# A change to a kernel

A Trainium2 kernel in raw Bass. Each change is traced through the code before it is run; then its result is given, and at the end why.

## The inputs

From the reference program:

~~~python
kernel_name = 'mk_adaln_attn_ffn_d2_seqx_r8_b4e510'
~~~

The reference program's inputs, by name, type and shape:

~~~text
x: float32 [4, 256, 256]
fside_BxSxS_0: float32 [4, 256, 256]
cond_512: float32 [4, 64]
L0_cond_w: float32 [256]
L0_cond_u: float32 [256]
L0_attn_Wq: float32 [256, 256]
L0_attn_bq: float32 [256]
L0_attn_Wk: float32 [256, 256]
L0_attn_bk: float32 [256]
L0_attn_Wv: float32 [256, 256]
L0_attn_bv: float32 [256]
L0_attn_Wo: float32 [256, 256]
L0_attn_bo: float32 [256]
L0_cond2_w: float32 [256]
L0_cond2_u: float32 [256]
L0_ffn_weight: bfloat16 [256, 256]
L1_cond_w: float32 [256]
L1_cond_u: float32 [256]
L1_attn_w_project: float32 [768, 256]
L1_attn_w_out: float32 [256, 256]
L1_cond2_w: float32 [256]
L1_cond2_u: float32 [256]
L1_ffn_wg_router: float32 [32, 256]
L1_ffn_w_gate: float32 [32, 256, 176]
L1_ffn_w_up: float32 [32, 256, 176]
L1_ffn_w_down: float32 [32, 176, 256]
L1_ffn_ws_gate: float32 [256, 352]
L1_ffn_ws_up: float32 [256, 352]
L1_ffn_ws_down: float32 [352, 256]
~~~

## The kernel

This version passes the check below. Parts that the changes do not touch are left out, as marked.

~~~python
from contextlib import ExitStack
import concourse.bass as bass
from concourse import mybir
P = 128
F32 = mybir.dt.float32
F32R = mybir.dt.float32r
BF16 = mybir.dt.bfloat16
I32 = mybir.dt.int32
U32 = mybir.dt.uint32
ACT = mybir.ActivationFunctionType
ALU = mybir.AluOpType
AX = mybir.AxisListType
B, T, C, TD = 4, 256, 256, 64
TOK = B * T
NC = C // P
NT = TOK // P
HEADS, HD = 16, 16
SLOT = 32
HPT = P // SLOT
QUADS = HEADS // HPT
# ... lines 21 to 23 left out
E, TOPK, F, FS = 32, 6, 176, 352
CAP = 2 * (TOK * TOPK // E)
CT = CAP // P
GT = T // P
GROUPS = NT // GT
ROWS = E * CAP
# ... lines 30 to 34 left out
LEFT = C
WEIGHTS = C + 1
RW = C + 1 + E
# ... lines 38 to 43 left out
def build(nc, A, out):
    ctx = ExitStack()
    with ctx:
        def sb(name, shape, dt=F32):
            return ctx.enter_context(nc.sbuf_tensor(name, shape, dt))
# ... lines 49 to 51 left out
        def sem(name):
            if name not in sems:
                sems[name] = ctx.enter_context(nc.semaphore(name))
            return sems[name]
        x = sb("x", [P, NC, TOK])
        side = sb("side", [P, NC, TOK])
        c_all = sb("c_all", [P, NC, TOK])
# ... lines 59 to 72 left out
        ident = sb("ident", [P, P])
# ... lines 74 to 94 left out
        S = ps("S", [P, HPT, 512])
        TB = ps("TB", [P, 2, 512])
        PJ = ps("PJ", [P, 512])
        OB = ps("OB", [P, 512])
# ... lines 99 to 108 left out
        x8 = sb("x8", [P, NC, TOK], BF16)
        y8 = sb("y8", [P, NC, TOK], BF16)
        w_router = sb("w_router", [P, NC, E])
        ws_gu = sb("ws_gu", [P, NC, 2, FS])
        ws_d = sb("ws_d", [P, FST, C])
        tri_b = sb("tri_b", [P, P], BF16)
        ones_b = sb("ones_b", [P, P], BF16)
        expert_of = sb("expert_of", [P, E])
        logit_max = sb("logit_max", [P, NT])
        logit = sb("logit", [P, NT, E])
        score = sb("score", [P, NT, E])
        score_sum = sb("score_sum", [P, 2, NT])
        top_w = sb("top_w", [P, NT, 8])
        top_e = sb("top_e", [P, NT, 8], U32)
        top_ef = sb("top_ef", [P, NT, 8])
        w_sum = sb("w_sum", [P, 2, NT])
        mask_b = sb("mask_b", [P, NT, E], BF16)
        place = sb("place", [P, NT, TOPK])
        valid = sb("valid", [P, NT, TOPK])
        slot = sb("slot", [P, 3, NT, TOPK])
        slot_i = sb("slot_i", [P, NT, TOPK], U32)
        left = sb("left", [P, NT])
        mask = sb("mask", [P, NT, E])
# ... lines 132 to 137 stand in the diff
        prob = sb_early("prob", [P, 2, HPT, 3 * P])
        eu = sb_early("eu", [P, 2, 2, NC, T])
        fwd = sb_early("fwd", [P, 2, NC, T])
# ... lines 141 to 155 stand in the diff
            n = 1
            for d in shape:
                n *= d
            names = "abcd"[:len(shape)]
            return flat[:, lo:lo + n].rearrange(f"p ({' '.join(names)}) -> p {' '.join(names)}",
                                                **dict(zip(names, shape)))
# ... lines 162 to 168 stand in the diff
        wd = over(x8m, 0, RINGE, 2, C)
        sil = over(ek, 3072, 2, CAP)
        ye_sb = over(sig, 0, 2, CT, C)
        xe_rows = nc.dram_tensor("xe_rows", [ROWS, RW], F32).ap()
        odd_out = nc.dram_tensor("odd_out", [TOK, C], F32).ap()
        block = ctx.enter_context(nc.Block())
        SPL = T // P
        HALVES = ((0, slice(0, P)), (1, slice(P, 3 * P)))
        def ratio_of(L, b, u):
            r = 2 * b + u // 2
            n = (2, 2 * B + 2)[L] + r
            i, bb = (((0, 2), (0, 3), (1, 0), (1, 1), (1, 2), (1, 3), (2, 0), None),
                     ((2, 2), (2, 3), (3, 0), (3, 1), (3, 2), (3, 3), None, None))[L][r] or (None, None)
# ... lines 182 to 188 stand in the diff
            return ap.bitcast(F32R)
        def tok(b):
            return bass.ds(b * T, T)
# ... lines 192 to 200 left out
        def _(eng):
            eng.dma_start(vec[:, :], A["vec"]).then_inc(sem("vec_in"), 16)
            eng.dma_start(cond[:, :, :], A["cond"].rearrange("(o b) t -> o b t", o=1).broadcast_to([P, B, TD])).then_inc(sem("cond_in"), 16)
# ... lines 204 to 207 left out
            eng.dma_start(ident[:, :], A["ident"]).then_inc(sem("const_in"), 16)
# ... lines 209 to 213 left out
            for n, t in (("w_router", w_router), ("ws_gu", ws_gu), ("ws_d", ws_d), ("tri", tri_b), ("ones", ones_b),
                         ("expert_of", expert_of), ("left", left)):
                eng.dma_start(t[tuple([slice(None)] * len(t.shape))], A[n]).then_inc(sem("moe_in"), 16)
# ... lines 217 to 239 left out
            eng.wait_ge(sem("c3_made"), B)
            for j in range(RINGE):
                load_weights(j, j, True)
            eng.wait_ge(sem("scattered"), 16 * NT * TOPK)
# ... lines 244 to 255 left out
        def _(eng):
# ... lines 257 to 278 left out
            for t in range(NT):
                eng.wait_ge(sem("weights_made"), t // GT + 1)
                eng.wait_ge(sem("slots_made"), t // GT + 1)
                eng.wait_ge(sem("x_tok_made"), t + 1)
# ... lines 283 to 286 left out
            def add(e, j, g):
# ... lines 288 to 291 left out
                for t in range(CT):
                    eng.indirect_dma_start((out, odd_out)[j % 2], bass.IndirectOffsetOnAxis(y_token[:, j, t:t + 1], 0),
                                           ye_sb[:, j % 2, t, :], None, bounds_check=TOK - 1, oob_is_err=False,
                                           compute_op=ALU.add).then_inc(sem(f"added_{j % 2}"), 16)
# ... lines 296 to 304 left out
            eng.dma_start(out.rearrange("(p r) c -> p (r c)", p=P), odd_out.rearrange("(p r) c -> p (r c)", p=P),
                          max_dma_last_dim=4096, accum_op=ALU.add).then_inc(sem("merged"), 16)
        @block.scalar
        def _(eng):
# ... lines 309 to 314 left out
            eng.activation(ew[:, :], vec[:, V_W:V_W + CONDS * NC], ACT.Exp).then_inc(sem("ew_made"), 1)
            eng.wait_ge(sem("ew_made"), 1)
            eng.activation(dw[:, :], ew[:, :], ACT.Exp, scale=-1.0).then_inc(sem("dw_made"), 1)
            eng.wait_ge(sem("k_capped"), 1)
            eng.activation(ek[:, 0, 0, :, :], ek[:, 1, 0, :, :], ACT.Exp).then_inc(sem("k_exp"), 1)
# ... lines 320 to 332 left out
            def inverse(n):
# ... lines 334 to 336 left out
                eng.activation(rden[:, 1, :, :], rden[:, 1, :, :], ACT.Exp, scale=-1.0).then_inc(sem("den_inv"), 1)
# ... lines 338 to 343 left out
            eng.activation(den_cap[:, :, :], neg_ln_q[:, :, :], ACT.Exp, scale=-1.0).then_inc(sem("ln_q"), 1)
# ... lines 345 to 347 left out
            eng.activation(ek[:, 0, 1:, :, :], ek[:, 1, 1:, :, :], ACT.Exp).then_inc(sem("k_exp"), 1)
# ... lines 349 to 351 left out
            def exps(L, v):
# ... lines 353 to 355 left out
                eng.activation(prob[:, v % 2, :, :], S[:, :, 0:3 * P], ACT.Exp).then_inc(sem(f"exp_{L}"), 1)
            def neg_out(L, v):
# ... lines 358 to 360 left out
                eng.activation(neg_rows[:, v % 2, :], TB[:, 0, 0:T], ACT.Copy).then_inc(sem(f"neg_out_{L}"), 1)
            def totals_inverse(L, b, c):
                eng.wait_ge(sem(f"pv_{L}"), b * QUADS + 2 * c + 2)
                eng.activation(den_o[:, 0, :], TB[:, 1, 0:T], ACT.Ln).then_inc(sem("total_ln"), 1)
                eng.wait_ge(sem("total_ln"), NC * (B * L + b) + c + 1)
                eng.activation(den_o[:, 0, :], den_o[:, 0, :], ACT.Exp, scale=-1.0).then_inc(sem("total_inv"), 1)
# ... lines 367 to 373 left out
            def q_out(L, b):
                eng.wait_ge(sem(f"q_mm_{L}"), b + 1)
                eng.wait_ge(sem("bq_masked"), 1)
                if b >= 2:
                    eng.wait_ge(sem(f"turned_score_{L}"), QUADS * (b - 1))
# ... lines 379 to 386 left out
            def k_out(L, b):
                src = OB if b == 0 else PJ
                eng.wait_ge(sem(f"k_mm_{L}"), b + 1)
                if b >= 2:
                    eng.wait_ge(sem(f"turned_score_{L}"), QUADS * (b - 1))
# ... lines 392 to 395 left out
            def v_out(L, b):
                eng.wait_ge(sem(f"v_mm_{L}"), b + 1)
                eng.wait_ge(sem("v_zeroed"), 1)
                if b >= 2:
                    eng.wait_ge(sem(f"pv_{L}"), QUADS * (b - 1))
                for par in range(2):
                    ins = eng.activation(v_sb[:, b % 2, :, par::2, par * HD:(par + 1) * HD],
                                         PJ[:, :].rearrange("p (t h d) -> p t h d", t=SPL, h=HEADS)[:, :, par::2, :],
                                         ACT.Copy)
                ins.then_inc(sem(f"v_out_{L}"), 1)
# ... lines 406 to 411 stand in the diff
                inverse((1, 2 * B + 1)[L])
                v_out(L, 0)
                neg_out(L, 0)
                for b in range(B):
# ... lines 416 to 421 stand in the diff
                            bonus_exp(i, bb, n, buf)
                        if u == 0 and b:
# ... lines 424 to 436 left out
                            q_out(L, b + 1)
                        if b < B - 1 and u == 1:
# ... lines 439 to 444 stand in the diff
                            eng.preload_act_table_set("natural_log_exp_and_others")
                totals_inverse(L, B - 1, 1)
                o_out(L, B - 1, 1)
                if L == 0:
                    sigmoid_x(L, B - 2)
# ... lines 450 to 459 left out
            for b in range(B + 1):
                if b < B:
                    eng.wait_ge(sem("lin8_mm"), b + 1)
                    eng.activation(y8[:, :, tok(b)], S[:, b, :].rearrange("p (c t) -> p c t", c=NC), ACT.Copy,
                                   scale=scale_ab[:, 0:1]).then_inc(sem("y8_made"), 1)
                if b:
                    sigmoid_x(8, b - 1)
            eng.preload_act_table_set("natural_log_exp_and_others")
# ... lines 468 to 482 stand in the diff
                if n >= 2:
                    eng.wait_ge(sem("shared_h"), n - 1)
                eng.activation(sg[rows, n % 2, :], S[rows, n % 2 * 2, :], ACT.Silu).then_inc(sem("shared_silu"), 1)
                if n % FST == FST - 1:
                    for t in range(n // FST * 4, n // FST * 4 + 4):
                        eng.wait_ge(sem("base_mm"), t + 1)
                        eng.activation(base[:, t, :], TB[:, t % 2, 0:C], ACT.Copy).then_inc(sem("base_made"), 1)
            def silu(e, j, first):
# ... lines 491 to 493 left out
                eng.activation(sil[:, j % 2, :], S[:, 0, 0:CAP], ACT.Silu).then_inc(sem("silu_made"), 1)
                eng.activation(sg[FH:, j % 2, 0:CAP], S[0:FH, 2, 0:CAP], ACT.Silu).then_inc(sem("silu_made"), 1)
            def rows_high(e, j):
                for k in range(NC):
                    eng.wait_ge(sem("x_turned"), NC * e + k + 1)
                    eng.activation(fast(xgT[:, j % 2, HI, k, :]), TB[:, k, 0:CAP], ACT.Copy).then_inc(sem("x_hi"), 1)
# ... lines 500 to 523 left out
        def _(eng):
# ... lines 525 to 590 left out
            def turned_scores(L, v):
                b, u = v // QUADS, v % QUADS
                eng.wait_ge(sem(f"max_{L}"), min(v + 2, B * QUADS))
                eng.wait_ge(sem(f"neg_out_{L}"), v + 1)
                for kt, (q_cols, cols) in enumerate(((slice(0, T), slice(0, T)), (slice(P, T), slice(T, 3 * P)))):
# ... lines 596 to 599 left out
                    for i in range(HPT):
                        rows = slice(i * SLOT, (i + 1) * SLOT)
                        eng.matmul(S[:, i, cols], pick[rows, :], neg_rows[rows, v % 2, q_cols], start=False, stop=False,
                                   skip_group_check=True)
                mask_diagonals(1).then_inc(sem(f"turned_score_{L}"), 1)
            def neg_mm(L, v):
# ... lines 606 to 611 stand in the diff
                ins.then_inc(sem(f"neg_mm_{L}"), 1)
            def pv(L, v):
                b, u = v // QUADS, v % QUADS
# ... lines 615 to 621 left out
                for dst, w in ((OB, None), (TB[:, 1, :], ones_p)):
                    for half, q_cols, p_cols in ((0, slice(0, T), slice(0, T)), (1, slice(P, T), slice(T, 3 * P))):
                        for i in range(HPT):
                            head = HEADS // NC * c + 2 * i + par
                            lhs = ones_p[:, par, :] if w is not None else v_sb[:, b % 2, half, head, :]
# ... lines 627 to 632 stand in the diff
                    q_mm(0, 0)
# ... lines 634 to 641 left out
                for b in range(B):
                    for u in range(QUADS):
# ... lines 644 to 655 left out
                        if b and u == 2:
# ... lines 657 to 663 stand in the diff
            for b in range(B):
# ... lines 665 to 668 left out
                for c in range(NC):
                    for k in range(NC):
                        ins = eng.matmul(S[:, b, c * T:(c + 1) * T], w8[:, k, c * P:(c + 1) * P], x8[:, k, tok(b)],
# ... lines 672 to 710 stand in the diff
                if n >= 2:
                    eng.wait_ge(sem("shared_h"), n - 1)
                for gu in range(2):
                    for k in range(NC):
                        ins = eng.matmul(S[0:rows, n % 2 * 2 + gu, :], ws_gu[:, k, gu, f * P:f * P + rows],
                                         c_all[:, k, h * 512:(h + 1) * 512], start=k == 0, stop=k == NC - 1)
                ins.then_inc(sem("shared_mm"), 1)
            def shared_out(h):
                for t in range(4 * h, 4 * h + 4):
                    if t >= 2:
                        eng.wait_ge(sem("base_made"), t - 1)
                    else:
                        eng.wait_ge(sem("x_tok_made"), NT)
                    for k in range(NC):
                        eng.matmul(TB[:, t % 2, k * P:(k + 1) * P], x[:, k, t * P:(t + 1) * P], ident[:, :],
                                   start=k == 0, stop=False, skip_group_check=True)
                    eng.wait_ge(sem("shared_h"), FST * (h + 1))
                    for f in range(FST):
                        rows = min(P, FS - f * P)
# ... lines 730 to 742 stand in the diff
                shared_in(n)
            shared_out(1)
            def turn_rows(e, j, g, first):
                eng.wait_ge(sem(f"xg_in{j % RINGE}"), 16 * (g + 1))
                for k in range(NC):
                    if first:
                        eng.wait_ge(sem("base_made"), NT)
# ... lines 750 to 797 left out
        def _(eng):
            eng.wait_ge(sem("cond_in"), 16)
            eng.tensor_reduce(tf[:, :], cond[:, :, :], AX.X, ALU.add).then_inc(sem("tf_sum"), 1)
# ... lines 801 to 804 left out
            eng.tensor_scalar(half_tf[:, :], tf[:, :], 0.5, 0.5, ALU.mult, ALU.add).then_inc(sem("tf_parts"), 1)
            eng.tensor_scalar(neg_out_tf[:, :], tf[:, :], -0.2 * DEN_SCALE, -0.8 * DEN_SCALE, ALU.mult, ALU.add).then_inc(sem("tf_parts"), 1)
# ... lines 807 to 812 left out
            eng.tensor_scalar(decay_p[:, :, :], decay[:, :, :], 1.0, None, ALU.add).then_inc(sem("decay_parts"), 1)
            eng.tensor_scalar(decay_m[:, :, :], decay[:, :, :], -1.0, 1.0, ALU.mult, ALU.add).then_inc(sem("decay_parts"), 1)
# ... lines 815 to 819 left out
            eng.reciprocal(inv_q[:, :, :], decay_qg[:, :, :]).then_inc(sem("inv_q"), 1)
# ... lines 821 to 827 left out
            def scan_forward(i, b, n, buf, kv):
                if kv == 0:
                    eng.wait_ge(sem("decay_spread"), n + 1)
                eng.tensor_tensor_scan(flat(fwd[:, kv, :, :]), decay_t[:, buf, 0:NC * T], ek_of(kv, b), 0.0,
                                       ALU.mult, ALU.add).then_inc(sem("forward"), 1)
# ... lines 833 to 835 left out
            def scan_backward(n, buf, kv):
# ... lines 837 to 839 left out
                eng.tensor_tensor_scan(flat(both[:, kv, :, :])[:, ::-1], decay_t[:, buf, NC * T:0:-1],
                                       flat(fwd[:, kv, :, :])[:, ::-1], 0.0,
                                       ALU.mult, ALU.add).then_inc(sem("backward"), 1)
# ... lines 843 to 883 left out
            def apply(dst, i, b, done, sigmoid, nsig, nratio):
                eng.wait_ge(sem(sigmoid), nsig)
                eng.wait_ge(sem("ratio_made"), nratio)
                eng.scalar_tensor_tensor(dst, sig[:, :, tok(b)], neg_out_tf[:, bass.ds(b, 1)],
                                         ratio_at(i, b), ALU.mult, ALU.mult).then_inc(sem(done), 1)
# ... lines 889 to 923 left out
            def condition_input(L, i, b, n, ngate, sigmoid, nsig):
# ... lines 925 to 933 left out
                gate(b, n, sigmoid, nsig)
# ... lines 935 to 941 stand in the diff
                                      apply_absolute_value=True).then_inc(sem("amax_x"), 1)
# ... lines 943 to 950 left out
            def scale_o(L, b, c):
                chunk = NC * (B * L + b) + c
                eng.wait_ge(sem("total_inv"), chunk + 1)
                eng.tensor_tensor(den_o[:, 1, :], TB[:, 1, 0:T], den_o[:, 0, :], ALU.mult).then_inc(sem("total_refined"), 1)
                eng.wait_ge(sem("total_refined"), 2 * chunk + 1)
                eng.scalar_tensor_tensor(den_o[:, 1, :], den_o[:, 1, :], 2.0, den_o[:, 0, :], ALU.subtract, ALU.mult)\
                   .then_inc(sem("total_refined"), 1)
                eng.wait_ge(sem("total_refined"), 2 * chunk + 2)
                if chunk:
                    eng.wait_ge(sem(f"o_out_{L}"), NC * b + c) if NC * b + c else eng.wait_ge(sem("o_out_0"), NC * B)
                eng.tensor_tensor(o_neg[:, :], OB[:, 0:T], den_o[:, 1, :], ALU.mult).then_inc(sem("o_scaled"), 1)
            def residual(L, b):
                eng.wait_ge(sem(f"y_mm_{L}"), b + 1)
                for c in range(NC):
                    bias = vec[:, V_BO + c:V_BO + c + 1] if L == 0 else 0.0
                    ins = eng.scalar_tensor_tensor(x[:, c, tok(b)], PJ[:, c * T:(c + 1) * T], bias,
                                                   x[:, c, tok(b)], ALU.add, ALU.add)
                ins.then_inc(sem(f"x_res_{L}"), 1)
            def quantise(dst, v, m, name, count):
# ... lines 970 to 974 left out
                eng.tensor_tensor(v, v, m, ALU.add).then_inc(sem(name), 1)
                eng.wait_ge(sem(name), count + 3)
                eng.tensor_tensor(dst, v, m, ALU.subtract).then_inc(sem(name + "_done"), 1)
            def quantise_rows(b):
# ... lines 979 to 982 left out
                eng.scalar_tensor_tensor(w, m, 1.5 * 2.0 ** -6, w, ALU.max, ALU.add).then_inc(sem("x8q"), 1)
# ... lines 984 to 986 left out
            def scale_of(j, gsem):
# ... lines 988 to 991 left out
                eng.reciprocal(inv8[:, j:j + 1], scale8[:, j:j + 1]).then_inc(sem("inv8"), 1)
                eng.wait_ge(sem("inv8"), 2 - j)
            def quantise_weight():
                scale_of(1, "gmax_w")
# ... lines 996 to 1001 stand in the diff
                    quantise_weight()
                for b in range(B):
                    for u in range(QUADS):
                        if b * QUADS + u + 1 < B * QUADS:
                            maxima(L, b * QUADS + u + 1)
# ... lines 1007 to 1018 left out
                        if ratio_now:
# ... lines 1020 to 1022 left out
                            else:
# ... lines 1024 to 1027 left out
                                if i == 2 * L and bb:
                                    gate(bb, n, *(("sig_made", 1), ("sig_8", bb + 1))[L])
# ... lines 1030 to 1043 stand in the diff
            scale_of(0, "gmax_all")
            eng.tensor_scalar(inv_low[:, :], inv8[:, 0:1], STEP8, None, ALU.mult).then_inc(sem("inv_low"), 1)
# ... lines 1046 to 1049 left out
            def residual_8(b):
                eng.wait_ge(sem("y8_made"), b + 1)
                eng.tensor_tensor(x[:, :, tok(b)], x[:, :, tok(b)], y8[:, :, tok(b)], ALU.add).then_inc(sem("x_res_8"), 1)
            for b in range(B):
# ... lines 1054 to 1057 left out
                if b == 2:
                    apply(cst[:, 0, :, :], 2, 0, "c_ready_1", "sig_8", 1, 2 * B + 1)
# ... lines 1060 to 1144 stand in the diff
                if n >= FST:
                    eng.wait_ge(sem("base_mm"), 4)
                eng.tensor_tensor(hs[rows, n % FST, :], sg[rows, n % 2, :], S[rows, n % 2 * 2 + 1, :], ALU.mult)\
                   .then_inc(sem("shared_h"), 1)
            def weights_split(e, j, g):
# ... lines 1150 to 1154 left out
                eng.tensor_tensor(fast(wgu_s[:, j % 2, LO, :, :]), wgu[:, j, :, :], wgu_s[:, j % 2, HI, :, :],
                                  ALU.subtract).then_inc(sem("wgu_low"), 1)
# ... lines 1157 to 1201 left out
def layout(inputs):
# ... lines 1203 to 1213 left out
    for at, n in ((V_BQ, "L0_attn_bq"), (V_BK, "L0_attn_bk"), (V_BO, "L0_attn_bo"), (V_BV, "L0_attn_bv")):
# ... lines 1215 to 1245 left out
    a["expert_of"] = np.tile(np.arange(E, dtype=np.float32), (P, 1))
# ... lines 1247 to 1259 left out
~~~

## The check

Each version is built for the chip and then run in the instruction-level simulator with its race detector on. The run must end, and the outputs must be finite and agree with the reference within bounds. A version can fail by a data race, a semaphore race, a deadlock, NaN or inf, wrong values, a read of memory that it has not written, or a refusal by the build. The simulator fills memory that was never written with NaN and refuses most reads of bytes that still belong to an earlier tile. The race detector takes semaphore waits and drains, with what follows from them, as order. Queue order serves between TensorE's matmuls and transposes, except in the row-tile case below; on another engine it does not order a compute instruction's write after an earlier compute instruction's read, whatever the distance. It also counts as data races, when nothing orders them, two engines on one PSUM bank and 32-partition quadrant, reads included; two matmuls from different row tiles of one tiling mode into one bank and quadrant; and two Pool instructions in which different Q7 cores both read or both write the same 16 partitions, the cores being counted from each operand's start partition. A wait on an engine's compute instruction covers its earlier compute instructions. Most reads of SBUF or PSUM bytes last written under another tensor's name are refused, padding included.

## Change 1, to the kernel above

~~~diff
--- before.py
+++ after.py
@@ -132,6 +132,7 @@
         y_weight = sb("y_weight", [P, RINGE, CT])
         y_token = sb("y_token", [P, RINGE, CT], U32)
         sg = sb("sg", [P, 2, 512])
+        x_tok = sb("x_tok", [P, NT, RW])
         early = ExitStack()
         def sb_early(name, shape, dt=F32):
             return early.enter_context(nc.sbuf_tensor(name, shape, dt))
@@ -141,15 +142,11 @@
         both = sb_early("both", [P, 2, NC, T])
         nd = sb_early("nd", [P, 2, NC, T])
         rden = sb_early("rden", [P, 2, NC, T])
-        wq = [sb_early(f"wq{l}", [P, NC, C]) for l in range(2)]
-        wk = [sb_early(f"wk{l}", [P, NC, C]) for l in range(2)]
-        wv = [sb_early(f"wv{l}", [P, NC, C]) for l in range(2)]
-        wo = [sb_early(f"wo{l}", [P, NC, C]) for l in range(2)]
+        w1 = [sb_early(f"{n}1", [P, NC, C]) for n in ("wq", "wk", "wv", "wo")]
         early.close()
         wgu_s = sb("wgu_s", [P, 2, 2, NC, GU])
         xgT = sb("xgT", [P, 2, 2, NC, CAP])
         hidden_f = sb("hidden_f", [P, 2, 2, CAP])
-        x_tok = sb("x_tok", [P, NT, RW])
         def over(t, lo, *shape):
             names = "abcd"[:len(t.shape) - 1]
             flat = t[tuple([slice(None)] * len(t.shape))].rearrange(f"p {' '.join(names)} -> p ({' '.join(names)})")
@@ -162,7 +159,7 @@
         w8f = over(c_all, 0, NC, C)
         w8m = over(c_all, NC * C, NC, C)
         x_low = over(prob, 0, NC, TOK)
-        chosen = over(prob, 0, NT, TOPK, E)
+        wq, wk, wv, wo = ((over(x_tok, i * NC * C, NC, C), w1[i]) for i in range(4))
         base = over(side, 0, NT, C)
         xg = over(ratio, 0, RINGE, CT, RW)
         wgu = over(ek, 0, RINGE, NC, GU)
@@ -182,7 +179,18 @@
             return None if i is None else (i, bb, n, n % 2)
         Q_MIN, DEN_SCALE = 2.0 ** -33, 2.0 ** -24
         STEP8 = 2.0 ** -20
-        SCORING, PLACING = 13, 6
+        SCORING, PLACING, EARLY = 13, 6, 2
+        def chosen_at(lo, hi):
+            half = (x8, y8)[lo // (NT // 2)][:, :, :].rearrange("p c t -> p (c t)").bitcast(F32)
+            first = lo - lo % (NT // 2)
+            return half[:, (lo - first) * TOPK * E:(hi - first) * TOPK * E].rearrange("p (t k e) -> p t k e", k=TOPK, e=E)
+        def logits_at(t):
+            return TB[:, 0, t % GT * E:(t % GT + 1) * E] if t < EARLY * GT else PJ[:, t * E:(t + 1) * E]
+        def rows_at(t):
+            return TB[:, 0, t % GT * C:(t % GT + 1) * C] if t < EARLY * GT else TB[:, t % 2, 0:C]
+        def places_at(lo, hi):
+            at, first = (TB[:, 0, :], lo - lo % GT) if lo < EARLY * GT else (OB, 0)
+            return at[:, (lo - first) * E:(hi - first) * E]
         def settle(eng, who):
             eng.sem_inc(sem(f"settled_{who}"), 1)
         def fast(ap):
@@ -406,6 +414,13 @@
             def sigmoid_x(L, b):
                 eng.wait_ge(sem(f"x_res_{L}"), b + 1)
                 eng.activation(sig[:, :, tok(b)], x[:, :, tok(b)], ACT.Sigmoid).then_inc(sem(f"sig_{L}"), 1)
+            def score_exp(q):
+                tiles = slice(q * GT, (q + 1) * GT)
+                eng.wait_ge(sem("logit_made"), q + 1)
+                eng.activation(score[:, tiles, :], logit[:, tiles, :], ACT.Exp).then_inc(sem("score_exp"), 1)
+            def row_out(t):
+                eng.wait_ge(sem("x_tok_mm"), (t // GT + 1) * GT if t < EARLY * GT else t + 1)
+                eng.activation(x_tok[:, t, 0:C], rows_at(t), ACT.Copy).then_inc(sem("x_tok_made"), 1)
             def attention(L):
                 k_out(L, 0)
                 q_out(L, 0)
@@ -416,6 +431,9 @@
                     for u in range(QUADS):
                         v = b * QUADS + u
                         ratio_now = ratio_of(L, b, u)
+                        if L and b >= B - 2 and u == 3:
+                            for t in range(GT):
+                                row_out((b - B + 2) * GT + t)
                         if ratio_now and u % 2 == 0:
                             i, bb, n, buf = ratio_now
                             spread_decay(i, bb, n, buf)
@@ -439,6 +457,11 @@
                             k_out(L, b + 1)
                         if b < B - 1 and u == 3:
                             v_out(L, b + 1)
+                        if L and (b, u) in ((B - 3, 3), (B - 2, 3)):
+                            sigmoid_x(1, b - B + 3)
+                            eng.preload_act_table_set("natural_log_exp_and_others")
+                        if L and b >= B - 2 and u == 2:
+                            score_exp(b - B + 2)
                         if L == 0 and b == B - 1 and u == 1:
                             for done in range(B - 2):
                                 sigmoid_x(L, done)
@@ -468,15 +491,12 @@
             spread_decay(2, 1, 2 * B + 1, 1)
             bonus_exp(2, 1, 2 * B + 1, 1)
             attention(1)
-            for b in range(B):
+            for b in range(EARLY, B):
                 sigmoid_x(1, b)
-            for q in range(GROUPS):
-                tiles = slice(q * GT, (q + 1) * GT)
-                eng.wait_ge(sem("logit_made"), q + 1)
-                eng.activation(score[:, tiles, :], logit[:, tiles, :], ACT.Exp).then_inc(sem("score_exp"), 1)
+            for q in range(EARLY, GROUPS):
+                score_exp(q)
                 for t in range(q * GT, (q + 1) * GT):
-                    eng.wait_ge(sem("x_tok_mm"), t + 1)
-                    eng.activation(x_tok[:, t, 0:C], TB[:, t % 2, 0:C], ACT.Copy).then_inc(sem("x_tok_made"), 1)
+                    row_out(t)
             for n in range(TOK // 512 * FST):
                 rows = slice(0, min(P, FS - n % FST * P))
                 eng.wait_ge(sem("shared_mm"), n + 1)
@@ -606,6 +626,12 @@
                 eng.wait_ge(sem(f"max_{L}"), v + 1)
                 if v:
                     eng.wait_ge(sem(f"neg_out_{L}"), v)
+                if L and v in (QUADS * (B - 2) + 3, QUADS * (B - 1) + 3):
+                    eng.wait_ge(sem("logit_made"), v // QUADS - B + 3)
+                if L and v == QUADS * (B - 1):
+                    eng.wait_ge(sem("x_tok_made"), GT)
+                if L and v == QUADS * (B - 1) + 2:
+                    eng.wait_ge(sem("placing"), 1)
                 for st in range(T // P):
                     ins = eng.matmul(TB[:, 0, st * P:(st + 1) * P], negmax[:, v % 2, st, :, :].rearrange("p i s -> p (i s)"),
                                      ident[:, :], start=True, stop=True)
@@ -627,6 +653,45 @@
                             ins = eng.matmul(dst[i * SLOT:(i + 1) * SLOT, q_cols], lhs, prob[:, v % 2, i, p_cols],
                                              start=half == 0 and par == 0, stop=half == 1 and par == 1)
                 ins.then_inc(sem(f"pv_{L}"), 1)
+            def logits(q):
+                eng.wait_ge(sem("c3_made"), q + 1)
+                if q < EARLY:
+                    eng.wait_ge(sem("neg_out_1"), QUADS * (q + 2) + 3)
+                if q == EARLY:
+                    eng.wait_ge(sem("x_res_1"), B)
+                for t in range(q * GT, (q + 1) * GT):
+                    for k in range(NC):
+                        ins = eng.matmul(logits_at(t), c_all[:, k, t * P:(t + 1) * P], w_router[:, k, :],
+                                         start=k == 0, stop=k == NC - 1)
+                ins.then_inc(sem("logit_mm"), 1)
+            def turn_tokens(t):
+                if t < EARLY * GT:
+                    eng.wait_ge(sem("logit_made"), t // GT + 1)
+                    eng.wait_ge(sem("neg_out_1"), QUADS * (t // GT + 2) + 4)
+                else:
+                    eng.wait_ge(sem("x_tok_made"), t - 1)
+                    eng.wait_ge(sem("placing"), PLACING * (EARLY - 1) + 1)
+                for k in range(NC):
+                    ins = eng.transpose(rows_at(t)[:, k * P:(k + 1) * P], c_all[:, k, t * P:(t + 1) * P], ident[:, :])
+                ins.then_inc(sem("x_tok_mm"), 1)
+            def places(q):
+                eng.wait_ge(sem("mask_made"), q + 1)
+                if q < EARLY:
+                    eng.wait_ge(sem("x_tok_made"), (q + 1) * GT)
+                    eng.wait_ge(sem("neg_out_1"), min(QUADS * (q + 3) + 2, B * QUADS))
+                else:
+                    eng.wait_ge(sem("placing"), PLACING * (q - 1) + 1)
+                t = q * GT
+                eng.matmul(places_at(t, t + GT), tri_b[:, :], mask_b[:, t:t + GT, :].rearrange("p t e -> p (t e)"),
+                           start=True, stop=False)
+                for before in range(t):
+                    eng.matmul(places_at(t, t + GT), ones_b[:, :], mask_b[:, before:before + 1, :].broadcast_to([P, GT, E]),
+                               start=False, stop=False)
+                for n in range(1, GT):
+                    ins = eng.matmul(places_at(t + n, t + GT), ones_b[:, :],
+                                     mask_b[:, t + n - 1:t + n, :].broadcast_to([P, GT - n, E]), start=False,
+                                     stop=n == GT - 1)
+                ins.then_inc(sem("place_mm"), 1)
             def attention(L):
                 if L == 0:
                     k_mm(0, 0)
@@ -657,7 +722,17 @@
                             y_mm(L, b - 1)
                         if b < B - 1 and u == 3:
                             v_mm(L, b + 1)
+                        if L and b >= B - 2 and u == 1:
+                            eng.wait_ge(sem("moe_in"), 112)
+                            logits(b - B + 2)
+                        if L and b >= B - 2 and u == 2:
+                            turn_tokens((b - B + 2) * GT)
+                            turn_tokens((b - B + 2) * GT + 1)
+                        if L and (b, u) == (B - 1, 0):
+                            places(0)
                 pv(L, B * QUADS - 1)
+                if L:
+                    places(1)
                 y_mm(L, B - 1)
             attention(0)
             eng.wait_ge(sem("w8q_done"), 1)
@@ -672,39 +747,6 @@
                                          start=k == 0, stop=k == NC - 1)
                 ins.then_inc(sem("lin8_mm"), 1)
             attention(1)
-            eng.wait_ge(sem("moe_in"), 112)
-            def logits(q):
-                eng.wait_ge(sem("c3_made"), q + 1)
-                if q:
-                    eng.wait_ge(sem("logit_made"), q)
-                else:
-                    eng.wait_ge(sem("x_res_1"), B)
-                for t in range(q * GT, (q + 1) * GT):
-                    for k in range(NC):
-                        ins = eng.matmul(PJ[:, t * E:(t + 1) * E], c_all[:, k, t * P:(t + 1) * P], w_router[:, k, :],
-                                         start=k == 0, stop=k == NC - 1)
-                ins.then_inc(sem("logit_mm"), 1)
-                for t in range(q * GT, (q + 1) * GT):
-                    if t >= 2:
-                        eng.wait_ge(sem("x_tok_made"), t - 1)
-                    for k in range(NC):
-                        ins = eng.transpose(TB[:, t % 2, k * P:(k + 1) * P], c_all[:, k, t * P:(t + 1) * P], ident[:, :])
-                    ins.then_inc(sem("x_tok_mm"), 1)
-            def places(q):
-                eng.wait_ge(sem("mask_made"), q + 1)
-                if q:
-                    eng.wait_ge(sem("placing"), PLACING * (q - 1) + 1)
-                t, cols = q * GT, slice(q * GT * E, (q + 1) * GT * E)
-                eng.matmul(OB[:, cols], tri_b[:, :], mask_b[:, t:t + GT, :].rearrange("p t e -> p (t e)"),
-                           start=True, stop=False)
-                for before in range(t):
-                    eng.matmul(OB[:, cols], ones_b[:, :], mask_b[:, before:before + 1, :].broadcast_to([P, GT, E]),
-                               start=False, stop=False)
-                for n in range(1, GT):
-                    ins = eng.matmul(OB[:, (t + n) * E:(t + GT) * E], ones_b[:, :],
-                                     mask_b[:, t + n - 1:t + n, :].broadcast_to([P, GT - n, E]), start=False,
-                                     stop=n == GT - 1)
-                ins.then_inc(sem("place_mm"), 1)
             def shared_in(n):
                 h, f = n // FST, n % FST
                 rows = min(P, FS - f * P)
@@ -730,13 +772,13 @@
                         ins = eng.matmul(TB[:, t % 2, 0:C], hs[0:rows, f, (t - 4 * h) * P:(t - 4 * h + 1) * P],
                                          ws_d[0:rows, f, :], start=False, stop=f == FST - 1, skip_group_check=True)
                     ins.then_inc(sem("base_mm"), 1)
-            logits(0)
-            for q in range(1, GROUPS):
+            for q in range(EARLY, GROUPS):
                 logits(q)
-                places(q - 1)
-            shared_in(0)
-            places(GROUPS - 1)
-            shared_in(1)
+                for t in range(q * GT, (q + 1) * GT):
+                    turn_tokens(t)
+                shared_in(q - EARLY)
+            places(2)
+            places(3)
             shared_in(2)
             shared_out(0)
             for n in range(FST, 2 * FST):
@@ -935,7 +977,7 @@
                 next_input(L, b, n, ngate)
             condition_input(0, 0, 1, 1, 2, "sig_made", 1)
             def condition(L, b):
-                apply(c_all[:, :, tok(b)], 1 + 2 * L, b, ("c8_made", "c3_made")[L], f"sig_{L}", b + 1, 2 * B * (L + 1))
+                apply(c_all[:, :, tok(b)], 1 + 2 * L, b, ("c8_made", "c3_made")[L], f"sig_{L}", b + 1, 3 * B + 1 + b if L else 2 * B)
                 if L == 0:
                     eng.wait_ge(sem("c8_made"), b + 1)
                     eng.tensor_reduce(amax_x[:, 0, b:b + 1], c_all[:, :, tok(b)], AX.XY, ALU.max,
@@ -996,6 +1038,84 @@
                 eng.tensor_scalar(w8f[:, :, :], w8raw[:, :, :], inv8[:, 1:2], None, ALU.mult).then_inc(sem("w8q"), 1)
                 eng.wait_ge(sem("w8q"), 1)
                 quantise(w8[:, :, :], w8f[:, :, :], w8m[:, :, :], "w8q", 1)
+            def along(v, n):
+                return v.rearrange("p (t o) -> p t o", o=1).broadcast_to([P, GT, n])
+            def by_expert(q):
+                at = TB[:, 0, 0:GT * E] if q < EARLY else PJ[:, q * GT * E:(q + 1) * GT * E]
+                return at.rearrange("p (t e) -> p t e", t=GT)
+            def subtract_max(q):
+                at, g = SCORING * q, slice(q * GT, (q + 1) * GT)
+                eng.wait_ge(sem("logit_mm"), q + 1)
+                eng.tensor_reduce(logit_max[:, g], by_expert(q), AX.X, ALU.max).then_inc(sem("scoring"), 1)
+                eng.wait_ge(sem("scoring"), at + 1)
+                eng.tensor_tensor(logit[:, g, :], by_expert(q), along(logit_max[:, g], E), ALU.subtract)\
+                   .then_inc(sem("logit_made"), 1)
+            def choose(q):
+                tiles, at = range(q * GT, (q + 1) * GT), SCORING * q
+                g = slice(q * GT, (q + 1) * GT)
+                eng.wait_ge(sem("score_exp"), q + 1)
+                eng.tensor_reduce(score_sum[:, 0, g], score[:, g, :], AX.X, ALU.add).then_inc(sem("scoring"), 1)
+                eng.wait_ge(sem("scoring"), at + 2)
+                eng.reciprocal(score_sum[:, 1, g], score_sum[:, 0, g]).then_inc(sem("scoring"), 1)
+                eng.wait_ge(sem("scoring"), at + 3)
+                eng.tensor_tensor(score[:, g, :], score[:, g, :], along(score_sum[:, 1, g], E), ALU.mult)\
+                   .then_inc(sem("scoring"), 1)
+                eng.wait_ge(sem("scoring"), at + 4)
+                for t in tiles:
+                    ins = eng.max(top_w[:, t, :], score[:, t, :])
+                ins.then_inc(sem("scoring"), 1)
+                eng.wait_ge(sem("scoring"), at + 5)
+                for t in tiles:
+                    ins = eng.max_index(top_e[:, t, :], top_w[:, t, :], score[:, t, :])
+                ins.then_inc(sem("scoring"), 1)
+                eng.wait_ge(sem("scoring"), at + 6)
+                eng.tensor_copy(top_ef[:, g, :], top_e[:, g, :]).then_inc(sem("scoring"), 1)
+                eng.wait_ge(sem("scoring"), at + 7)
+                for t in tiles:
+                    ins = eng.tensor_tensor(chosen_at(t, t + 1)[:, 0],
+                                            expert_of[:, :].rearrange("p (o e) -> p o e", o=1).broadcast_to([P, TOPK, E]),
+                                            top_ef[:, t, 0:TOPK].rearrange("p (k o) -> p k o", o=1)
+                                            .broadcast_to([P, TOPK, E]), ALU.is_equal)
+                ins.then_inc(sem("scoring"), 1)
+                eng.wait_ge(sem("scoring"), at + 8)
+                eng.tensor_reduce(mask[:, g, :], chosen_at(q * GT, (q + 1) * GT).rearrange("p t k e -> p t e k"), AX.X, ALU.add)\
+                   .then_inc(sem("scoring"), 1)
+                eng.wait_ge(sem("scoring"), at + 9)
+                eng.tensor_copy(mask_b[:, g, :], mask[:, g, :]).then_inc(sem("mask_made"), 1)
+                eng.tensor_reduce(w_sum[:, 0, g], top_w[:, g, 0:TOPK], AX.X, ALU.add).then_inc(sem("scoring"), 1)
+                eng.wait_ge(sem("scoring"), at + 10)
+                eng.tensor_scalar(w_sum[:, 1, g], w_sum[:, 0, g], 1e-20, None, ALU.add).then_inc(sem("scoring"), 1)
+                eng.wait_ge(sem("scoring"), at + 11)
+                eng.reciprocal(w_sum[:, 0, g], w_sum[:, 1, g]).then_inc(sem("scoring"), 1)
+                eng.wait_ge(sem("scoring"), at + 12)
+                eng.tensor_tensor(mask[:, g, :], mask[:, g, :], along(w_sum[:, 0, g], E), ALU.mult)\
+                   .then_inc(sem("scoring"), 1)
+                eng.wait_ge(sem("scoring"), at + SCORING)
+                eng.tensor_copy(x_tok[:, g, LEFT:LEFT + 1], left[:, g].rearrange("p (t o) -> p t o", o=1))
+                eng.tensor_tensor(x_tok[:, g, WEIGHTS:WEIGHTS + E], mask[:, g, :], score[:, g, :], ALU.mult)\
+                   .then_inc(sem("weights_made"), 1)
+            def place_group(q):
+                g, at = slice(q * GT, (q + 1) * GT), PLACING * q
+                eng.wait_ge(sem("place_mm"), q + 1)
+                for t in range(q * GT, (q + 1) * GT):
+                    ins = eng.tensor_tensor(chosen_at(t, t + 1)[:, 0], chosen_at(t, t + 1)[:, 0],
+                                            places_at(t, t + 1).rearrange("p (o e) -> p o e", o=1)
+                                            .broadcast_to([P, TOPK, E]), ALU.mult)
+                ins.then_inc(sem("placing"), 1)
+                eng.wait_ge(sem("placing"), at + 1)
+                eng.tensor_reduce(place[:, g, :], chosen_at(q * GT, (q + 1) * GT), AX.X, ALU.add).then_inc(sem("placing"), 1)
+                eng.wait_ge(sem("placing"), at + 2)
+                eng.tensor_scalar(valid[:, g, :], place[:, g, :], float(CAP), None, ALU.is_lt).then_inc(sem("placing"), 1)
+                eng.wait_ge(sem("placing"), at + 3)
+                eng.tensor_tensor(slot[:, 0, g, :], place[:, g, :], valid[:, g, :], ALU.mult).then_inc(sem("placing"), 1)
+                eng.tensor_scalar(slot[:, 2, g, :], valid[:, g, :], -float(ROWS), float(ROWS), ALU.mult, ALU.add)\
+                   .then_inc(sem("placing"), 1)
+                eng.wait_ge(sem("placing"), at + 5)
+                eng.scalar_tensor_tensor(slot[:, 1, g, :], top_ef[:, g, 0:TOPK], float(CAP), slot[:, 0, g, :],
+                                         ALU.mult, ALU.add).then_inc(sem("placing"), 1)
+                eng.wait_ge(sem("placing"), at + PLACING)
+                eng.tensor_tensor(slot_i[:, g, :], slot[:, 1, g, :], slot[:, 2, g, :], ALU.add)\
+                   .then_inc(sem("slots_made"), 1)
             def attention(L):
                 maxima(L, 0)
                 if L == 0:
@@ -1030,14 +1150,33 @@
                                     next_input(L, bb, n, bb + 1 if L == 0 else B + bb)
                                 else:
                                     make_ratio(i, bb, n)
+                        if L and b >= B - 2 and u == 0:
+                            condition(1, b - B + 2)
+                        if L and b >= B - 2 and u == 1:
+                            subtract_max(b - B + 2)
+                        if L and b >= B - 2 and u == 3:
+                            choose(b - B + 2)
+                        if L and (b, u) == (B - 1, 0):
+                            place_group(0)
                 if L == 0:
-                    condition(L, 0)
-                scale_o(L, B - 1, 1)
-                if L == 0:
-                    condition(L, 1)
-                residual(L, B - 1)
-                for b in range(0 if L else 2, B):
-                    condition(L, b)
+                    condition(0, 0)
+                    scale_o(0, B - 1, 1)
+                    condition(0, 1)
+                    residual(0, B - 1)
+                    condition(0, 2)
+                    condition(0, 3)
+                else:
+                    scale_o(1, B - 1, 1)
+                    place_group(1)
+                    residual(1, B - 1)
+                    condition(1, 2)
+                    condition(1, 3)
+                    subtract_max(2)
+                    choose(2)
+                    subtract_max(3)
+                    choose(3)
+                    place_group(2)
+                    place_group(3)
             attention(0)
             eng.wait_ge(sem("gmax_x"), 1)
             eng.tensor_reduce(gmax[:, 0:1], amax_x[:, 1, :], AX.X, ALU.max).then_inc(sem("gmax_all"), 1)
@@ -1060,85 +1199,6 @@
             residual_8(B - 1)
             condition_input(1, 2, 1, 2 * B + 1, B + 1, "sig_8", 2)
             attention(1)
-            lg = PJ[:, 0:NT * E].rearrange("p (t e) -> p t e", t=NT)
-            def along(v, n):
-                return v.rearrange("p (t o) -> p t o", o=1).broadcast_to([P, GT, n])
-            def choose(q):
-                tiles, at = range(q * GT, (q + 1) * GT), SCORING * q
-                g = slice(q * GT, (q + 1) * GT)
-                eng.wait_ge(sem("logit_mm"), q + 1)
-                eng.tensor_reduce(logit_max[:, g], lg[:, g, :], AX.X, ALU.max).then_inc(sem("scoring"), 1)
-                eng.wait_ge(sem("scoring"), at + 1)
-                eng.tensor_tensor(logit[:, g, :], lg[:, g, :], along(logit_max[:, g], E), ALU.subtract)\
-                   .then_inc(sem("logit_made"), 1)
-                eng.wait_ge(sem("score_exp"), q + 1)
-                eng.tensor_reduce(score_sum[:, 0, g], score[:, g, :], AX.X, ALU.add).then_inc(sem("scoring"), 1)
-                eng.wait_ge(sem("scoring"), at + 2)
-                eng.reciprocal(score_sum[:, 1, g], score_sum[:, 0, g]).then_inc(sem("scoring"), 1)
-                eng.wait_ge(sem("scoring"), at + 3)
-                eng.tensor_tensor(score[:, g, :], score[:, g, :], along(score_sum[:, 1, g], E), ALU.mult)\
-                   .then_inc(sem("scoring"), 1)
-                eng.wait_ge(sem("scoring"), at + 4)
-                for t in tiles:
-                    ins = eng.max(top_w[:, t, :], score[:, t, :])
-                ins.then_inc(sem("scoring"), 1)
-                eng.wait_ge(sem("scoring"), at + 5)
-                for t in tiles:
-                    ins = eng.max_index(top_e[:, t, :], top_w[:, t, :], score[:, t, :])
-                ins.then_inc(sem("scoring"), 1)
-                eng.wait_ge(sem("scoring"), at + 6)
-                eng.tensor_copy(top_ef[:, g, :], top_e[:, g, :]).then_inc(sem("scoring"), 1)
-                eng.wait_ge(sem("scoring"), at + 7)
-                for t in tiles:
-                    ins = eng.tensor_tensor(chosen[:, t, :, :],
-                                            expert_of[:, :].rearrange("p (o e) -> p o e", o=1).broadcast_to([P, TOPK, E]),
-                                            top_ef[:, t, 0:TOPK].rearrange("p (k o) -> p k o", o=1)
-                                            .broadcast_to([P, TOPK, E]), ALU.is_equal)
-                ins.then_inc(sem("scoring"), 1)
-                eng.wait_ge(sem("scoring"), at + 8)
-                eng.tensor_reduce(mask[:, g, :], chosen[:, g, :, :].rearrange("p t k e -> p t e k"), AX.X, ALU.add)\
-                   .then_inc(sem("scoring"), 1)
-                eng.wait_ge(sem("scoring"), at + 9)
-                eng.tensor_copy(mask_b[:, g, :], mask[:, g, :]).then_inc(sem("mask_made"), 1)
-                eng.tensor_reduce(w_sum[:, 0, g], top_w[:, g, 0:TOPK], AX.X, ALU.add).then_inc(sem("scoring"), 1)
-                eng.wait_ge(sem("scoring"), at + 10)
-                eng.tensor_scalar(w_sum[:, 1, g], w_sum[:, 0, g], 1e-20, None, ALU.add).then_inc(sem("scoring"), 1)
-                eng.wait_ge(sem("scoring"), at + 11)
-                eng.reciprocal(w_sum[:, 0, g], w_sum[:, 1, g]).then_inc(sem("scoring"), 1)
-                eng.wait_ge(sem("scoring"), at + 12)
-                eng.tensor_tensor(mask[:, g, :], mask[:, g, :], along(w_sum[:, 0, g], E), ALU.mult)\
-                   .then_inc(sem("scoring"), 1)
-                eng.wait_ge(sem("scoring"), at + SCORING)
-                eng.tensor_copy(x_tok[:, g, LEFT:LEFT + 1], left[:, g].rearrange("p (t o) -> p t o", o=1))
-                eng.tensor_tensor(x_tok[:, g, WEIGHTS:WEIGHTS + E], mask[:, g, :], score[:, g, :], ALU.mult)\
-                   .then_inc(sem("weights_made"), 1)
-            def place_group(q):
-                g, at = slice(q * GT, (q + 1) * GT), PLACING * q
-                eng.wait_ge(sem("place_mm"), q + 1)
-                for t in range(q * GT, (q + 1) * GT):
-                    ins = eng.tensor_tensor(chosen[:, t, :, :], chosen[:, t, :, :],
-                                            OB[:, t * E:(t + 1) * E].rearrange("p (o e) -> p o e", o=1)
-                                            .broadcast_to([P, TOPK, E]), ALU.mult)
-                ins.then_inc(sem("placing"), 1)
-                eng.wait_ge(sem("placing"), at + 1)
-                eng.tensor_reduce(place[:, g, :], chosen[:, g, :, :], AX.X, ALU.add).then_inc(sem("placing"), 1)
-                eng.wait_ge(sem("placing"), at + 2)
-                eng.tensor_scalar(valid[:, g, :], place[:, g, :], float(CAP), None, ALU.is_lt).then_inc(sem("placing"), 1)
-                eng.wait_ge(sem("placing"), at + 3)
-                eng.tensor_tensor(slot[:, 0, g, :], place[:, g, :], valid[:, g, :], ALU.mult).then_inc(sem("placing"), 1)
-                eng.tensor_scalar(slot[:, 2, g, :], valid[:, g, :], -float(ROWS), float(ROWS), ALU.mult, ALU.add)\
-                   .then_inc(sem("placing"), 1)
-                eng.wait_ge(sem("placing"), at + 5)
-                eng.scalar_tensor_tensor(slot[:, 1, g, :], top_ef[:, g, 0:TOPK], float(CAP), slot[:, 0, g, :],
-                                         ALU.mult, ALU.add).then_inc(sem("placing"), 1)
-                eng.wait_ge(sem("placing"), at + PLACING)
-                eng.tensor_tensor(slot_i[:, g, :], slot[:, 1, g, :], slot[:, 2, g, :], ALU.add)\
-                   .then_inc(sem("slots_made"), 1)
-            choose(0)
-            for q in range(1, GROUPS):
-                choose(q)
-                place_group(q - 1)
-            place_group(GROUPS - 1)
             for n in range(TOK // 512 * FST):
                 rows = slice(0, min(P, FS - n % FST * P))
                 eng.wait_ge(sem("shared_silu"), n + 1)
~~~

### Trace

1. Hunks in order.
 - `x_tok` moves ahead of the early stack. `wq..wo` of layer 0 become views of `x_tok`; layer 1 keeps `w1`.
 - `chosen` moves from `prob` to bitcasts of `x8`/`y8`. New `EARLY = 2`, `chosen_at`, `logits_at`, `rows_at`, `places_at`.
 - Scalar: `score_exp`, `row_out`, with `sigmoid_x(1, ..)` inside the attention loop; the tail starts at `EARLY`.
 - TensorE: `neg_mm` gains waits on `logit_made`, `x_tok_made`, `placing`. `logits`, `turn_tokens`, `places` are defined earlier, with new waits, and called at b = 2, 3. The tail runs q = 2, 3 with `shared_in(q - EARLY)` between.
 - Vector: `condition` waits for `3 * B + 1 + b`; `subtract_max` is split from `choose`; calls go into the loop and a new tail.

2. Do the views fit? `wq..wo` take 4 * 512 = 2048 floats, and `x_tok` has 8 * 289 = 2312. `over` keeps the tensor's name. Layer 1 writes `x_tok` only from b = 2 on, behind `x_res_1` and everything that layer 0's projections fed. `chosen_at` uses 4 * 192 = 768 floats of the 1024 in each half. `x8` was last read by the lin8 matmuls and `y8` by `residual_8`, both before attention(1)'s chain. These views fit.

3. Is the ratio ready in `condition(1, b)`? For L = 1, (3, 0) has r = 2 and n = 12, so `ratio_made` is 13 = 3 * 4 + 1. (3, 3) has r = 5 and n = 15, so 16 = 13 + 3. Vector makes (3, 0) during b = 1 and (3, 1) by b = 1, u = 3; conditions 0 and 1 come at (2,0) and (3,0). The counts agree.

4. Is `sig` overwritten too soon? `sigmoid_x(1, 0)` runs at scalar (1,3) after `x_res_1` >= 1, and `sigmoid_x(1, 1)` at (2,3) after 2. The reads of the old `sig` in tok(0) and tok(1) belong to input conditioning that vector issued before those residuals. The exact residual positions in the loop are left out; the tensor side issues `y_mm(1, b - 1)` at u = 2, which is in time.

5. TB bank 0 in b = 2. `logits(0)` at (2,1) waits `neg_out_1` >= 4 * 2 + 3 = 11, thus through v = 10. `neg_mm(11)` waits `logit_made` >= 11 // 4 - 4 + 3 = 1, so vector's `subtract_max(0)` is done. `turn_tokens(0)` and (1) wait `neg_out_1` >= 12 and fill columns 0:512. `row_out(0)` waits `x_tok_mm` >= 2, since both tiles share the bank. `neg_mm(12)` waits `x_tok_made` >= 2. Each handover of this bank has a wait.

6. TB bank 0 in b = 3. `places(0)` at (3,0) waits `mask_made` >= 1, `x_tok_made` >= 2 and `neg_out_1` >= min(14, 16) = 14. `neg_mm(14)` waits `placing` >= 1, set after `place_group(0)` has read TB. `logits(1)` waits `neg_out_1` >= 15, and `neg_mm(15)` waits `logit_made` >= 15 // 4 - 1 = 2. `turn_tokens(2)`, (3) wait for 16. `places(1)` waits `x_tok_made` >= 4. Its columns are `places_at(2, 4)` = 0:64 and `places_at(3, 4)` = 32:64, which vector reads likewise.

7. A cycle among these? Vector reaches `choose(0)` at (2,3), whose `score_exp` scalar issued at (2,2), after `logit_made` 1 from vector (2,1). `place_group(0)` needs `places(0)`, which needs `mask_made` 1 and `neg_out` through v = 13; `maxima` for v = 13 precedes `place_group(0)` on vector. Scalar `row_out` at (2,3) needs transposes issued at (2,2). The printed lines show no cycle.

8. Tail on TensorE, q = 2. `logits(2)` waits `c3_made` >= 3 and `x_res_1` >= 4, so PJ's last y reads are over. It writes PJ columns 128:192. `turn_tokens(4)` waits `x_tok_made` >= 3 and `placing` >= 6 * 1 + 1 = 7: vector's TB bank 0 read in `place_group(1)` is done. `turn_tokens(5)` waits `x_tok_made` >= 4. TB bank 1 was last read by `scale_o`, before `x_res_1` = 4. `shared_in(0)` has n = 0 and waits for nothing.

9. Tail, q = 3. Does anything hold `logits(3)` behind vector's read of PJ? The removed code had `if q: eng.wait_ge(sem("logit_made"), q)`. The new one waits `c3_made` >= 4, then has `if q < EARLY` (false) and `if q == EARLY` (false). It writes `PJ[:, t * E:(t + 1) * E]` for t = 6, 7, columns 192:256 over all 128 partitions.
 Vector issues `condition(1, 3)`, which brings `c3_made` to 4, and only after that `subtract_max(2)`. That reduces `PJ[:, 128:192]` after `logit_mm` >= 3, then reads it again in the subtract that increments `logit_made` to 3.

10. Could an earlier TensorE wait imply `logit_made` >= 3? `x_tok_made` >= 3 and >= 4 are met by the four `row_out` calls inside attention(1): t = 0, 1 at (2,3) and t = 2, 3 at (3,3). Only `x_tok_made` >= 5 would pass through `score_exp(2)` and so `logit_made` 3, and that is first demanded by `turn_tokens(6)`, after `logits(3)`. `placing` >= 7 is from `place_group(1)`, before `subtract_max(2)`. `x_res_1` and `c3_made` also precede it. No path remains. The columns are disjoint, but the Trainium skill's PSUM page states that TensorE and VectorE must not be in one bank and quadrant at once, whichever bytes they touch.

11. Remaining places. `places(2)` writes OB after `placing` >= 7, past `scale_o`'s OB reads; `places(3)` waits `placing` >= 13, after vector's OB read for q = 2. `turn_tokens(6)` and (7) wait `x_tok_made` >= 5 and 6, freeing their TB banks. `shared_in(0)` and (1) write S banks 0 to 3, last read by the exps that precede the final `pv`.

12. Weighing. The attention interleave is guarded at each handover of TB bank 0. The PJ bank lost its `logit_made` wait for q = 3: the fourth logits group is unordered with vector's two PJ reads of the third. No wait orders them on any schedule, so the detector should report a PSUM bank race. The columns differ, so values alone would not reveal it. The forecast is a data race.

Verdict before the run: it fails with a data race (chance of passing: 5 in 100).

### Result

The version failed with a data race.

~~~text
PsumBankConflict: PSUM bank conflict (core 0): DVE READ(PJ) and the earlier PE WRITE(PJ) both use PSUM bank 6, partitions 0-31, and nothing orders them: the earlier instruction is PE instruction #2038 and engine DVE is only synchronized with PE instructions through #2026.
Prior Instruction I-3815 :  PE Matmult out=[dt.float32@PJ_set+224:[[512, 128], [1, 32]]] in=[dt.float32@w_router_set+32:[[64, 128], [1, 32]], dt.float32@c_all_set+1920:[[2048, 128], [1, 128]]] start_tensor_calc=False stop_tensor_calc=True tile_size=(128, 128) tile_position=(0, 0)  update:S[logit_mm]++1
Current Instruction I-5520 : DVE TensorReduce wait:S[logit_mm]>=3 out=[dt.float32@logit_max_set+4:[[8, 128], [1, 2]]] in=[dt.float32@PJ_set+128:[[512, 128], [32, 2], [1, 32]]] op=AluOpType.max axis=AxisListType.X  update:S[scoring]++1
~~~

## Trying a fix

Steps 9 and 10 found this fault. PE instruction #2038 writes PJ+224, tile 7 from `logits(3)`. The DVE TensorReduce reads PJ+128 in `subtract_max(2)`, ordered only through #2026. `logits(3)` must wait for `logit_made` >= 3, which covers both DVE reads.

~~~diff
--- before.py
+++ after.py
@@ -660,4 +660,6 @@
                 if q == EARLY:
                     eng.wait_ge(sem("x_res_1"), B)
+                if q > EARLY:
+                    eng.wait_ge(sem("logit_made"), q)
                 for t in range(q * GT, (q + 1) * GT):
                     for k in range(NC):
~~~

The new wait orders group 3's PJ writes after the reduce and subtract of group 2. It cannot close a cycle: `subtract_max(2)` needs only `logit_mm` 3, issued earlier, and `c3_made` 4 already precedes it on vector. No count changes. Other printed bank handovers in the tail have waits. The remaining risk is a fault behind this one, in left-out tensor aliases or the shared and expert phases, which the stopped run had not fully reached. Chance of passing: 87 in 100.

The patched version passed the check.

The patched version passed, which confirms in the simulator that the one wait was missing and that it closes no cycle; the patched version was not run on a chip. The patch cures the fault. It gives up only the overlap of `logits(3)` with `subtract_max(2)`, which the bank rule forbids, and keeps the whole interleave of the change. The printed lines show no second place to mend.

## Why change 1 failed

The deciding rule, in the check and in the Trainium skill's PSUM page, is that two engines may not be in one bank and quadrant together, whatever the columns. By that page an actual overlap on trn2 raises `PSUM_COLLISION` and mostly gives the reader wrong data; whether the two accesses would meet in time on a chip was not measured. Before the change, `if q: eng.wait_ge(sem("logit_made"), q)` protected these lines for each later group.

The trace in hindsight. Steps 9 and 10 decided it and hold: they compared the removed wait with the two new conditions, then looked for another wait that could stand in for it and found none. Step 12's remark that values alone would not reveal the fault can hold only for the simulator: on a chip, a collision can corrupt what the reader gets although the columns differ. Step 4 rests in part on left-out lines for the residuals inside the loop. The pass of the patched version settles, for the simulator, the doubts closed in steps 2 to 8 and 11: the views, the TB handovers, the absence of a cycle, and the OB and S reuse.

To carry over. When a per-iteration wait is rewritten as cases for an early and a first late iteration, evaluate it for every remaining iteration, and check that accesses of two engines to the same PSUM bank and quadrant are still ordered, even in other columns.
